# A change to a kernel

A Trainium2 kernel in raw Bass. Each change is traced through the code before it is run; then its result is given, and at the end why.

## The inputs

The reference program's inputs, by name, type and shape:

~~~text
x: float32 [2, 256, 512]
ctx_4096: float32 [2, 512, 512]
L0_attn_Wq: float32 [512, 512]
L0_attn_Wk: float32 [512, 128]
L0_attn_Wv: float32 [512, 128]
L0_attn_Wo: float32 [512, 512]
L0_xattn_Wq: float32 [512, 512]
L0_xattn_bq: float32 [512]
L0_xattn_Wk: float32 [512, 512]
L0_xattn_bk: float32 [512]
L0_ffn_w_gate: float32 [1376, 512]
L0_ffn_w_up: float32 [1376, 512]
L0_ffn_w_down: float32 [512, 1376]
~~~

## The kernel

This version passes the check below. Parts that the changes do not touch are left out, as marked.

~~~python
from contextlib import ExitStack
import numpy as np
import concourse.bass as bass
from concourse import mybir
F32 = mybir.dt.float32
F32R = mybir.dt.float32r
F16 = mybir.dt.float16
BF16 = mybir.dt.bfloat16
ALU = mybir.AluOpType
ACT = mybir.ActivationFunctionType
AX = mybir.AxisListType
P = 128
B, T, D = 2, 256, 512
TT = B * T // P
KD = D // P
HEADS, KV, DH = 32, 8, 16
GROUP = HEADS // KV
NG = B * KV
CTX = 512
PT = CTX // P
INNER = 1376
IT = 11
# ... lines 23 to 29 stand in the diff
INTER_SCALE = 1.0 / 16
def inner_rows(it):
    return P if it < IT - 1 else LAST
def decoder_layer(nc, x_d, ctx_d, ctxT_d, wqkv_d, wo_d, xwq_d, xwk_d, bq_d, bk_d,
                  gate_d, up_d, down_d, ident_d, mask_d, rope_d, out_d):
    stack = ExitStack()
    with stack:
        def sb(name, shape, dt=F32, where=stack):
            return where.enter_context(nc.sbuf_tensor(name, shape, dt))
# ... lines 39 to 43 left out
        def sem(name):
            return stack.enter_context(nc.semaphore(name))
        x = sb("x", [P, TT, D])
        xn = sb("xn", [P, 2, D])
# ... lines 48 to 64 left out
        wo, wo_r = sb_twice("wo", [P, KD, D])
        xwq, xwq_r = sb_twice("xwq", [P, KD, D])
# ... lines 67 to 84 left out
        wqkv_lo0 = sb("wqkv_lo0", [P, QKV], F32R, places)
        places.close()
        ctx_cols = sb("ctx_cols", [P, KD, T])
# ... lines 88 to 94 stand in the diff
        vaug = sb("vaug", [P, TT, KV, 2 * DH])
        stat = sb("stat", [P, 2, 6])
# ... lines 97 to 103 stand in the diff
        neground = sb("neground", [P, 1])
        mx = sb("mx", [P, 2, 2, 2, 2])
        mT = sb("mT", [2 * GROUP, 2, P], F32R)
        oT = sb("oT", [P, 2, T])
        rden = sb("rden", [P, 2, 2, GROUP])
        part = sb("part", [P, 3, 5])
# ... lines 110 to 124 left out
        raw = sb("raw", [P, IT * D], F32, raw_scope)
# ... lines 126 to 134 left out
        ks = sb("ks", [P, B, KV, T], F32R, early)
# ... lines 136 to 164 left out
        wqkv_lo1 = sb("wqkv_lo1", [P, QKV], F32R, places)
        places.close()
        ctx_tok[1] = sb("ctx_tok1", [P, 2, D])
# ... lines 168 to 173 stand in the diff
        wqkv_in = [sem(f"wqkv_in{k}") for k in range(KD)]
        const_in, xw_in, wo_in, raw_in = (
            sem("const_in"), sem("xw_in"), sem("wo_in"), sem("raw_in"))
        ones_placed, k_low_copied = sem("ones_placed"), sem("k_low_copied")
        k_placed, q_placed = [sem(f"k_placed{b}") for b in range(B)], [
            [sem(f"q_placed{b}{t}") for t in range(2)] for b in range(B)]
        ctxT_in, ctx_in = [sem(f"ctxT_in{b}") for b in range(B)], [sem(f"ctx_in{b}") for b in range(B)]
# ... lines 181 to 190 stand in the diff
        tab_ps, tab_sb, w_high, w_low = sem("tab_ps"), sem("tab_sb"), sem("w_high"), sem("w_low")
        qkv_ps, rope_read, roped_ready = sem("qkv_ps"), sem("rope_read"), sem("roped_ready")
        hi_ready, lo_ready = sem("hi_ready"), sem("lo_ready")
        vT_sb, v_ps, v_sb = sem("vT_sb"), sem("v_ps"), sem("v_sb")
        side_full = [sem(f"side_full{s}") for s in range(4)]
        side_read = [sem(f"side_read{s}") for s in range(4)]
        column_ps, column_read = sem("column_ps"), sem("column_read")
        split_hi, split_lo, evacuated_hi = sem("split_hi"), sem("split_lo"), sem("evacuated_hi")
        smax_ps, max_done, mT_ps, m_sb = sem("smax_ps"), sem("max_done"), sem("mT_ps"), sem("m_sb")
        sT_ps, exp_done, causal_done = sem("sT_ps"), sem("exp_done"), sem("causal_done")
        pv_ps, pv_sb, oT_ps, norm_done = sem("pv_ps"), sem("pv_sb"), sem("oT_ps"), sem("norm_done")
# ... lines 202 to 243 left out
        def wait_whole(eng, w, c):
            if (w, c) in POOL_CHUNKS:
                eng.wait_ge(pool_whole, POOL_CHUNKS.index((w, c)) + 1)
# ... lines 247 to 282 stand in the diff
                 ("g", 1, 1), ("low", "ctx", 0), ("ffn", 4), ("high", "ctx", 2), ("high", "ctx", 3),
                 ("xs", 2), ("low", "ctx", 1), ("low", "ctx", 2), ("xs", 3), ("low", "ctx", 3), ("xpT", 2),
# ... lines 285 to 292 stand in the diff
            return ps[:, bank_of, T:T + 1]
        def column_no(piece):
            return [COLUMN_AT[n] for n in COLUMNS].index(piece) + 1
        def beside(it, slot):
            return BESIDE[it][slot]
        in_bank = ("u", "a", "c", "cc", "wo", "xT", "g", "xs", "xpT", "xo")
        SIDE_BANKS = (6, 7, 1, 0)
        side_at, used = {}, [0] * len(SIDE_BANKS)
# ... lines 301 to 311 left out
        def side_bank(*piece):
            return ps[:, SIDE_BANKS[side_at[piece][0]], :]
        def wait_side(eng, *piece):
            s, n = side_at[piece]
            eng.wait_ge(side_full[s], n + 1)
        def wait_side_read(eng, *piece):
# ... lines 318 to 323 stand in the diff
        def wait_split(eng, name):
            eng.wait_ge(split_lo, 1 + max(n for n, s in enumerate(SPLITS) if s[0] == name))
        def low_part(name):
            return split[name][2]
        def side_done(*piece):
            return side_read[side_at[piece][0]]
        def whole(eng, unit, w, c):
# ... lines 331 to 339 left out
        def _(sp):
            def load_x(t):
                b, q = divmod(t, 2)
                sp.dma_start(x[:, t, :], x_d[b, q * P:(q + 1) * P, :]).then_inc(x_in[t], 16)
            for t in range(TT):
                load_x(t)
                if t == 1:
                    sp.dma_start(ident[:, :], ident_d).then_inc(ident_in, 16)
            for k in range(KD):
# ... lines 349 to 361 stand in the diff
                    if not high:
                        sp.wait_ge(k_low_copied, b + 1)
                    for c in copies:
                        for o in range(2):
                            src = (roped_hi if high else roped_lo)[:, 0, o, b * T:(b + 1) * T]
                            sp.dma_start(ks[2 * c + o:P:8, b, :, :].bitcast(F32), src.bitcast(F32)
                                         ).then_inc(k_placed[b], 16)
            def scatter_q(pair, b, o):
                if o == 0 and pair == 1:
                    sp.wait_ge(q_zeroed[b], 1)
                for high, copies in ((True, (0, 1)), (False, (2,))):
                    sp.wait_ge(hi_ready if high else lo_ready, 2 * pair + o + (3 if high else 1))
# ... lines 374 to 394 left out
            for i in range(NG):
# ... lines 396 to 398 left out
                if i == 6:
                    for b in range(B):
                        for t in range(2):
                            sp.wait_ge(q_placed[b][t], 16 * 6)
                    sp.dma_start(wo[:, :, :], wo_d.rearrange("(k p) n -> p k n", p=P)).then_inc(wo_in, 16)
                if i == CTX_LOAD:
                    sp.wait_ge(sT_ps, KV)
                    load_context(0)
# ... lines 407 to 413 stand in the diff
                        lo = k * INNER // D
                        hi = min((k + 1) * INNER // D, IT - 1)
                        sp.dma_start(raw[:, lo * D:hi * D].rearrange("p (k n) -> p k n", k=hi - lo),
                                     down_d[lo * P:hi * P, :].rearrange("(k p) n -> p k n", p=P)
                                     ).then_inc(raw_in, 16)
                        if k == KD - 1:
                            sp.dma_start(raw[0:LAST, (IT - 1) * D:IT * D], down_d[(IT - 1) * P:INNER, :]
                                         ).then_inc(raw_in, 16)
            sp.wait_ge(sT_ps, NG)
            load_context(1)
            for t in range(TT):
                b, q = divmod(t, 2)
                sp.wait_ge(out_ready, t + 1)
                sp.dma_start(out_d[b, q * P:(q + 1) * P, :], x[:, t, :]).then_inc(out_stored, 16)
            sp.wait_ge(out_stored, 16 * TT)
        @block.gpsimd
        def _(pool):
            nc.gpsimd.memset(neghalf[:, :], -0.5).then_inc(consts_set, 1)
            nc.gpsimd.memset(ones[:, :], 1.0).then_inc(consts_set, 1)
            nc.gpsimd.memset(vaug[:, :, :, DH:2 * DH], 1.0).then_inc(consts_set, 1)
            pool.wait_ge(consts_set, 3)
            def root(n):
# ... lines 436 to 445 stand in the diff
            pool.wait_ge(const_in, 16 * 4)
            for c in range(2):
                for z in range(2):
                    nc.gpsimd.tensor_copy(angles[:, c, :, z, :, :], rope[:, :, c, 8 * c:8 * c + 8].unsqueeze(
                        3).broadcast_to([P, 2, 8, 8])).then_inc(angles_set, 1)
            root(2)
            root(3)
            for n in range(3 * KD):
                kind, k = divmod(n, KD)
                pool.wait_ge(w_high, n + 1)
                for to, w, high in zip(packed(kind, low_weights(k)), loaded(kind, wqkv[:, k, :]), packed(kind, wqkv_hi[:, k, :])):
                    ins = nc.gpsimd.tensor_tensor(to, w, high.bitcast(F32), ALU.subtract)
                ins.then_inc(w_low, 1)
            pool.wait_ge(const_in, 16 * 4)
            pool.wait_ge(ident_in, 16)
            nc.gpsimd.tensor_copy(identb[:, :], ident[:, :]).then_inc(bkbc_set, 1)
# ... lines 462 to 469 stand in the diff
                        whole(pool, nc.gpsimd, *piece[1:])
                    if piece[0] in ("wo", "xo"):
                        root(norm_no(1 if piece[0] == "wo" else 2, piece[1]))
            for it in range(NG + 4):
                i = it - 2
                if 0 <= i < NG:
# ... lines 476 to 486 left out
        def _(act):
            act.dma_start(rope[:, :, :, :], rope_d).then_inc(const_in, 16)
            act.dma_start(maskf[:, :], mask_d).then_inc(const_in, 16)
            act.dma_start(bqk[:, 0, :], bq_d).then_inc(const_in, 16)
            act.dma_start(bqk[:, 1, :], bk_d).then_inc(const_in, 16)
            def tile_T(t):
# ... lines 493 to 503 stand in the diff
                for to, w in zip(packed(kind, wqkv_hi[:, k, :]), loaded(kind, wqkv[:, k, :])):
                    ins = nc.scalar.copy(to, w)
                ins.then_inc(w_high, 1)
            def high_keys(b):
                cols = slice(b * T, (b + 1) * T)
                act.wait_ge(roped_ready, 2 * b + 2)
                for to in (slice(0, 64), slice(64, P)):
                    nc.scalar.copy(roped_hi[to, 0, :, cols], turned[0:64, 0, :, cols]).then_inc(hi_ready, 1)
            def copy_low_keys(b):
                cols = slice(b * T, (b + 1) * T)
# ... lines 514 to 520 left out
            def high_roped(pair, o):
                act.wait_ge(roped_ready, 2 * pair + o + 3)
                if pair == 2:
                    for b in range(B):
                        act.wait_ge(k_placed[b], 16 * 6)
# ... lines 526 to 533 stand in the diff
                nc.scalar.activation(to, raw[0:rows, at:at + n], ACT.Abs,
                                     accum_out=part[0:rows, w, c:c + 1]).then_inc(abs_done, 1)
            def ternary(w, c):
# ... lines 537 to 540 left out
                nc.scalar.activation(tern_target(w)[0:rows, at:at + n], raw[0:rows, at:at + n], ACT.Sign,
                                     bias=neground[0:rows, :]).then_inc(tern_ready, 1)
            def xattn_prob(t):
# ... lines 544 to 546 left out
                nc.scalar.activation(xprob[:, t % 2, :], side_bank("xs", t), ACT.Exp, bias=xnb[:, t:t + 1],
                                     scale=D ** -0.5, accum_out=xsum[:, t:t + 1]).then_inc(side_done("xs", t), 1)
# ... lines 549 to 555 left out
            def ffn_high(n):
# ... lines 557 to 560 left out
                nc.scalar.copy(in_hi[0:r, n % 3, :], inter[0:r, n % 2, :]).then_inc(in_hi_ready, 1)
            def side(pieces):
                for piece in pieces:
                    kind, arg = piece[0], piece[1:]
                    if kind == "high":
                        name, k = arg
# ... lines 567 to 573 stand in the diff
                    if kind in ("a", "cc", "g", "xpT"):
                        wait_side(act, *piece)
                    if kind == "a":
                        m, half = arg
                        nc.scalar.copy(amat[:, m, half * T:(half + 1) * T], side_bank(*piece)[:, 0:T]
# ... lines 579 to 586 stand in the diff
                        ternary(*arg)
                    elif piece in EVACUATED:
                        if kind == "cc":
# ... lines 590 to 615 left out
                    elif kind == "g":
                        b, half = arg
# ... lines 618 to 625 left out
                    elif kind == "xpT":
                        t = arg[0]
                        nc.scalar.copy(xprobT[:, t % 2, :, :], side_bank(*piece).rearrange("p (k q) -> p k q", k=PT)
                                       ).then_inc(side_done(*piece), 1)
                    elif kind == "ffn":
# ... lines 631 to 633 left out
            act.wait_ge(consts_set, 3)
            nc.scalar.mul(neground[:, :], neghalf[:, :], 2.0 * ROUND).then_inc(neground_set, 1)
# ... lines 636 to 652 stand in the diff
            high_weights(2, 0)
            high_weights(2, 1)
# ... lines 655 to 693 left out
        def _(dve):
# ... lines 695 to 701 left out
            def stats(n):
                s = n % 4
                link(nc.vector.bn_stats(stat[:, n % 2, :], x[:, tile_of(n), :]))
                link(nc.vector.bn_aggr(mv[:, s, :], stat[:, n % 2, :]))
                if n >= TT:
                    dve.wait_ge(rstd_ready, n - 1)
                nc.vector.tensor_scalar(veps[:, s:s + 1], mv[:, s, 1:2], EPS, None, ALU.add).then_inc(var_ready, 1)
# ... lines 709 to 715 stand in the diff
                dve.wait_ge(xnT_high, t + 1)
                cols = slice(t * P, (t + 1) * P)
                nc.vector.tensor_tensor(xnT_lo[:, :, cols], bank(t).rearrange("p (k q) -> p k q", k=KD),
                                        xnT_hi[:, :, cols].bitcast(F32), ALU.subtract).then_inc(xnT_low, 1)
            def turn(src, to, to_sin, rows, blocks):
                for c, out in ((0, to), (1, to_sin)):
                    nc.vector.tensor_tensor(out, src, tab[0:rows, c, :].unsqueeze(1).broadcast_to([rows, blocks, T]),
                                            ALU.mult).then_inc(rope_read, 1)
            def rotate_keys(b):
                dve.wait_ge(qkv_ps, b + 1)
                dve.wait_ge(tab_sb, 1)
                cols = slice(b * T, (b + 1) * T)
# ... lines 728 to 733 left out
            def low_keys(b):
                cols = slice(b * T, (b + 1) * T)
# ... lines 736 to 738 left out
            def rotate(pair):
# ... lines 740 to 750 left out
                nc.vector.tensor_tensor(cos[:, 1, :], cos[:, 1, :], sin[:, 0, :], ALU.add).then_inc(roped_ready, 1)
            def low_roped(pair):
                s = pair % 2
                for o in range(2):
                    dve.wait_ge(hi_ready, 2 * pair + o + 3)
                    if pair == 2 and o == 0:
                        for b in range(B):
# ... lines 758 to 776 stand in the diff
            low_keys(1)
            rotate(1)
# ... lines 779 to 781 left out
            nc.vector.tensor_tensor_reduce(stat[:, 0, 0:KD], bqk[:, 0, :], bqk[:, 1, :], 1.0, 0.0,
                                           ALU.mult, ALU.add, dotp[:, :]).then_inc(dot_ready, 1)
# ... lines 784 to 787 left out
                nc.vector.tensor_scalar(scl[:, w:w + 1], column(("sum", w)), 1.0 / (D * INNER), None,
                                        ALU.mult).then_inc(column_read, 1)
# ... lines 790 to 795 left out
            def add_self(t):
                wait_side(dve, "wo", t)
                nc.vector.tensor_tensor(x[:, t, :], x[:, t, :], side_bank("wo", t), ALU.add
                                        ).then_inc(side_done("wo", t), 1)
                wait_side_read(dve, "wo", t)
                stats(norm_no(1, t))
            def before(layer, t):
                n = norm_no(layer, t) - 2
                if n >= TT:
                    wait_side(dve, "xT", 1 + (n - TT) % 4 // 2, tile_of(n))
                else:
# ... lines 807 to 813 stand in the diff
                    wait_side(dve, "xpT", t - 2)
                link(nc.vector.tensor_tensor_reduce(xprob[:, t % 2, :], xn[:, norm_no(1, t) % 2, :], ubc[:, :], 1.0,
                                                    0.0, ALU.mult, ALU.add, xr[:, t:t + 1]))
                link(nc.vector.tensor_tensor(xr[:, t:t + 1], xr[:, t:t + 1], cvec[:, KD:KD + 1], ALU.add))
            def x_bias(t):
                c = slice(t, t + 1)
                wait_side(dve, "xs", t)
                link(nc.vector.tensor_reduce(xmx[:, c], side_bank("xs", t), AX.X, ALU.max))
                link(nc.vector.tensor_tensor(xmx[:, c], xmx[:, c], xr[:, c], ALU.add))
                link(nc.vector.tensor_tensor(xnb[:, c], xr[:, c], xmx[:, c], ALU.subtract))
                nc.vector.tensor_scalar(xnb[:, c], xnb[:, c], D ** -0.5, None, ALU.mult).then_inc(xnb_ready, 1)
# ... lines 825 to 828 left out
                nc.vector.scalar_tensor_tensor(out=x[:, t, :], in0=side_bank("xo", t), scalar=xrs[:, t:t + 1],
                                               in1=x[:, t, :], op0=ALU.mult, op1=ALU.add
                                               ).then_inc(side_done("xo", t), 1)
# ... lines 832 to 839 left out
            def ffn(n):
# ... lines 841 to 880 left out
            def take_column(piece):
                dve.wait_ge(column_ps, column_no(piece))
                if piece[0] == "dot":
                    nc.vector.tensor_copy(cvec[:, KD:KD + 1], column(piece)).then_inc(column_read, 1)
                    return
                scale_of(piece[1])
                if piece[1] == 2:
                    link(nc.vector.tensor_tensor(out_scale[:, 0:1], scl[:, 0:1], scl[:, 1:2], ALU.mult))
                    link(nc.vector.tensor_scalar(out_scale[:, 1:2], out_scale[:, 0:1], scl[:, 2:3],
                                                 1.0 / INTER_SCALE, ALU.mult, ALU.mult))
            def side(pieces):
                for piece in pieces:
                    kind, arg = piece[0], piece[1:]
                    if kind == "low":
                        name, k = arg
                        dve.wait_ge(split_hi, SPLITS.index(arg) + 1)
                        whole_chunk = split[name][0][:, k, :]
                        nc.vector.tensor_tensor(low_part(name)[:, k, :], whole_chunk,
                                                split[name][1][:, k, :].bitcast(F32), ALU.subtract
                                                ).then_inc(split_lo, 1)
                    elif piece in EVACUATED:
                        low_parts(piece)
                    elif kind == "c":
                        wait_side(dve, *piece)
                        row = crow[:, :, :]
                        nc.vector.tensor_tensor(row, side_bank(*piece)[:, 0:KD * 32].rearrange("p (k r) -> p k r", k=KD),
                                                fold[:, :].unsqueeze(1).broadcast_to([P, KD, 32]),
                                                ALU.mult).then_inc(side_done(*piece), 1)
                        wait_side_read(dve, *piece)
                        nc.vector.tensor_reduce(cvec[:, 0:KD], row, AX.X, ALU.add).then_inc(c_ready, 1)
                    elif kind == "part":
                        sum_parts(*arg)
                    elif kind == "whole":
                        whole(dve, nc.vector, *arg)
                    elif kind == "wo":
                        add_self(*arg)
                    elif kind == "n2":
                        cross_input(*arg)
                    elif kind == "xs":
                        x_bias(*arg)
                    elif kind == "xo":
                        add_cross(*arg)
                    elif kind == "n3":
                        normalise(norm_no(2, arg[0]), lambda: before(2, arg[0]))
                    elif kind == "hl":
                        h_low(arg[0])
                    elif kind == "ffn":
                        ffn(*arg)
            dve.wait_ge(consts_set, 3)
            for it in range(NG + 4):
                i = it - 4
                if 0 <= i < NG:
# ... lines 933 to 936 left out
                    for q in range(2):
                        nc.vector.tensor_tensor(
# ... lines 939 to 941 left out
                            ALU.mult).then_inc(norm_done, 1)
                i = it
                if i < NG:
# ... lines 945 to 947 left out
                    nc.vector.tensor_reduce(mx[:, i % 2, :, :, 0], bank(2).rearrange("p (z h k) -> p z h k", z=2, h=2),
                                            AX.X, ALU.max).then_inc(max_done, 1)
                    nc.vector.tensor_reduce(mx[:, i % 2, :, :, 1],
# ... lines 951 to 966 stand in the diff
            def transpose_tile(to, src):
                for k in range(KD):
# ... lines 969 to 978 stand in the diff
                for c in range(2):
                    for q in range(2):
                        at = slice(c * T + q * P, c * T + (q + 1) * P)
                        mm = nc.tensor.transpose(ps[:, 6, at], angles[:, c, q, :, :, :].rearrange(
                            "p z d s -> p (z d s)"), ident[:, :])
                mm.then_inc(tab_ps, 1)
            def keys_high(b):
                cols = slice(b * T, (b + 1) * T)
# ... lines 987 to 995 left out
            def keys_low(b):
                cols = slice(b * T, (b + 1) * T)
                for k in range(KD):
                    pe.wait_ge(w_low, k + 1)
                    for o in range(2):
                        mm = nc.tensor.matmul(ps[:, 4 + b, o * T:(o + 1) * T],
# ... lines 1002 to 1004 left out
            def project(pair):
# ... lines 1006 to 1010 left out
                for o in range(2):
                    out = bank(PAIR_BANK[pair] + o)
                    cols = slice((2 * pair + o) * P, (2 * pair + o + 1) * P)
# ... lines 1014 to 1018 left out
                    for k in range(KD):
                        pe.wait_ge(w_low, KD * pair + k + 1)
                        mm = nc.tensor.matmul(out, low_weights(k)[:, cols], xnT_hi[:, k, :], start=False,
                                              stop=(k == KD - 1))
                    mm.then_inc(qkv_ps, 1)
            def values_T():
                pe.wait_ge(vT_sb, 2)
                for t in range(TT):
                    for half in range(2):
                        mm = nc.tensor.transpose(ps[:, 3, t * P + 64 * half:t * P + 64 * half + 64],
                                                 vT[64:P, t // 2, half, t % 2 * P:(t % 2 + 1) * P],
                                                 ident[64:P, 64:P])
                mm.then_inc(v_ps, 1)
            def three_passes(to, left, left_lo, right, right_lo):
                for k in range(KD):
                    for n, (lhs, rhs) in enumerate(((left, right), (left, right_lo), (left_lo, right))):
# ... lines 1035 to 1060 stand in the diff
                                mm = nc.tensor.matmul(
                                    to[32 * j:32 * j + 32, 0:KD * 32].rearrange("p (m r) -> p m r", m=KD),
                                    bqbc[:, k, 0:32],
                                    xwk[:, k, :].rearrange("p (m j r) -> p j m r", m=KD, r=32)[:, j],
                                    start=(k == 0), stop=(k == KD - 1), tile_position=(0, 32 * j))
                    elif kind == "cc":
                        t = arg[0]
                        pe.wait_ge(norm_done, 2 * KV * (t // 2 + 1))
                        mm = transpose_tile(to, ctx_tok[t // 2][:, t % 2, :])
                    elif kind == "wo":
# ... lines 1071 to 1073 left out
                        cols = slice(t % 2 * P, (t % 2 + 1) * P)
                        if t >= 2:
                            wait_split(pe, "wo")
                            mm = three_passes(to, lambda k: ctx_cols1[0][:, k, cols],
                                              lambda k: ctx_cols1[1][:, k, cols],
                                              lambda k: split["wo"][1][:, k, :], lambda k: low_part("wo")[:, k, :])
                        for k in range(KD if t < 2 else 0):
                            mm = nc.tensor.matmul(to, ctx_cols[:, k, cols], wo[:, k, :],
                                                  start=(k == 0), stop=(k == KD - 1))
                    elif kind == "xT":
                        n = norm_no(*arg)
                        pe.wait_ge(xn_ready, xn_count(n))
                        mm = transpose_tile(to, xn[:, n % 2, :])
                    elif kind == "g":
                        b, half = arg
# ... lines 1089 to 1093 left out
                        for j in range(2):
                            m = 2 * half + j
                            for k in range(KD):
                                mm = nc.tensor.matmul(to[:, j * T:(j + 1) * T], amat[:, k, m * P:(m + 1) * P],
                                                      xnT[:, k, b * T:(b + 1) * T],
                                                      start=(k == 0), stop=(k == KD - 1))
                    elif kind == "xs":
# ... lines 1101 to 1105 left out
                        cols = slice(t % 2 * P, (t % 2 + 1) * P)
                        if b == 1:
                            wait_split(pe, "ctxT")
                            mm = three_passes(to, lambda k: gT1_hi[:, k, cols], lambda k: gT1_lo[:, k, cols],
# ... lines 1110 to 1137 left out
            def ffn_up(n):
                b, it = divmod(n, IT)
                r = inner_rows(it)
                cols = slice(it * P, it * P + r)
# ... lines 1142 to 1152 left out
                for w, where, ready in ((gate_q, 0, gate_ps), (up_q, 2, up_ps)):
                    if n >= 2 and where == 2:
                        pe.wait_ge(inter_ready, n - 1)
                    for k in range(KD):
                        for h in (h_hi, h_lo):
                            mm = nc.tensor.matmul(ps[0:r, where + n % 2, 0:T], w[:, k, cols],
# ... lines 1159 to 1161 left out
            def ffn_down(n):
# ... lines 1163 to 1169 left out
                for q in range(2):
                    for half in (in_hi, in_lo):
                        mm = nc.tensor.matmul(bank(4 + q), half[0:r, n % 3, q * P:(q + 1) * P],
# ... lines 1173 to 1175 left out
                    mm.then_inc(down_ps, 1)
            pe.wait_ge(consts_set, 2)
            def keep_busy(n):
                for _ in range(n):
                    nc.tensor.matmul(bank(7, P), ones[:, :], ones[:, :], start=True, stop=True)
            for _ in range(WARM_UP):
                nc.tensor.matmul(bank(7), ones[:, :], ones[:, :].unsqueeze(1).broadcast_to([P, 4, P]),
# ... lines 1183 to 1195 stand in the diff
            keys_low(1)
            project(1)
            values_T()
# ... lines 1199 to 1201 left out
            def scores_by_query(i):
# ... lines 1203 to 1222 left out
                def late(z, h):
                    nc.tensor.matmul(ps[:, z, h * T:(h + 1) * T], qs[rows[z], b, s + h, P:T],
                                     ks[rows[z], b, g, :], start=False, stop=True, skip_group_check=True)
                nc.tensor.matmul(bank(2).rearrange("p (h k) -> p h k", h=4), identb[:, :],
                                 tri.broadcast_to([P, 4, P]), start=True, stop=False, skip_group_check=True)
                mask_late(1)
                early(0, 0)
# ... lines 1230 to 1237 stand in the diff
                pe.wait_ge(first_rows, i + 1)
                early(1, 0)
                early(1, 1).then_inc(smax_ps, 1)
            def maxima_T(i):
                pe.wait_ge(max_done, 2 * (i + 1))
                nc.tensor.transpose(ps[0:2 * GROUP, 0, 0:P], mx[:, i % 2, :, :, :].rearrange("p z h q -> p (z h q)"),
                                    ident[:, :]).then_inc(mT_ps, 1)
# ... lines 1245 to 1273 left out
            def weighted_values(i):
# ... lines 1275 to 1286 left out
                for h in range(GROUP):
                    j = h % 2 * 2 + h // 2
                    mm = nc.tensor.matmul(ps[32 * h:32 * h + 32, 7, P:T], vaug[:, 2 * b + 1, g, :],
                                          prob[:, i % 2, 4 * T + j * P:4 * T + (j + 1) * P], start=False,
                                          stop=True, tile_position=(0, 32 * h))
                mm.then_inc(pv_ps, 1)
            def output_T(i):
                pe.wait_ge(pv_sb, i + 1)
                for q in range(2):
# ... lines 1296 to 1308 stand in the diff
                side_products(beside(it, 1))
# ... lines 1310 to 1322 stand in the diff
    import concourse.bacc as _bacc
    from concourse.bass_utils import run_bass_kernel_spmd as _run
    a = {k: np.asarray(v) for k, v in inputs.items()}
# ... lines 1326 to 1349 left out
~~~

## The check

Each version is built for the chip and then run in the instruction-level simulator with its race detector on. The run must end, and the outputs must be finite and agree with the reference within bounds. A version can fail by a data race, a semaphore race, a deadlock, NaN or inf, wrong values, a read of memory that it has not written, or a refusal by the build. The simulator fills memory that was never written with NaN and refuses most reads of bytes that still belong to an earlier tile.

## Change 1, to the kernel above

~~~diff
--- before.py
+++ after.py
@@ -23,7 +23,7 @@
 LAST = INNER - (IT - 1) * P
 QK = (HEADS + KV) * DH
 QKV = QK + KV * DH
-WARM_UP = 3
+WARM_UP = 4
 MASKED = -1.0e30
 EPS = 1e-5
 ROUND = 1.5 * 2.0 ** 23
@@ -88,7 +88,6 @@
         crow = sb("crow", [P, KD, 32])
         ubc = sb("ubc", [P, D])
         bqk = sb("bqk", [P, 2, KD])
-        bkbc = sb("bkbc", [P, KD, P])
         bqbc = sb("bqbc", [P, KD, 32])
         dotp = sb("dotp", [P, 1])
         cvec = sb("cvec", [P, KD + 1])
@@ -97,7 +96,6 @@
         mv = sb("mv", [P, 4, 2])
         veps = sb("veps", [P, 4])
         rstd = sb("rstd", [P, 4])
-        shift = sb("shift", [P, 4])
         neghalf = sb("neghalf", [P, 1])
         ones = sb("ones", [P, P])
         fold = sb("fold", [P, 32])
@@ -168,6 +166,7 @@
         gT0 = sb("gT0", [P, KD, T])
         xprob = sb("xprob", [P, 2, CTX])
         xprobT = sb("xprobT", [P, 2, PT, P])
+        bkq, bkq_term = xprob[:, 0, :], xprob[:, 1, :]
         ps = stack.enter_context(nc.psum_tensor("ps", [P, 8, D], F32))
         x_in = [sem(f"x_in{t}") for t in range(TT)]
         ident_in = sem("ident_in")
@@ -181,10 +180,11 @@
         m_placed = [sem("m_placed0"), sem("m_placed1")]
         out_stored = sem("out_stored")
         consts_set, bkbc_set, k_zeroed = sem("consts_set"), sem("bkbc_set"), sem("k_zeroed")
+        bkq_set = sem("bkq_set")
+        up_in = [sem(f"up_in{k}") for k in range(KD)]
         q_zeroed = [sem("q_zeroed0"), sem("q_zeroed1")]
         dot_ready, c_ready, neground_set = sem("dot_ready"), sem("c_ready"), sem("neground_set")
         var_ready, rstd_ready, xn_ready = sem("var_ready"), sem("rstd_ready"), sem("xn_ready")
-        shift_ready, xn_act = sem("shift_ready"), sem("xn_act")
         first_rows, second_rows = sem("first_rows"), sem("second_rows")
         xnT_ps, xnT_high, xnT_low = sem("xnT_ps"), sem("xnT_high"), sem("xnT_low")
         angles_set = sem("angles_set")
@@ -247,36 +247,36 @@
             else:
                 eng.wait_ge(dve_whole, DVE_CHUNKS.index((w, c)) + 1)
         def xn_count(n):
-            return n + 1 if n < 2 else n - 1
+            return n + 1
         def norm_no(layer, t):
             return t if layer == 0 else TT + 4 * (t // 2) + 2 * (layer - 1) + t % 2
         BEFORE = [("a", 0, 0), ("a", 0, 1)]
         BESIDE = [
-            ([("part", 0)], [], [("u", 0)]),
-            ([("whole", 0, 0), ("whole", 0, 1)], [("whole", 0, 2), ("whole", 0, 3)], [("tern", 0, 0), ("u", 1)]),
-            ([], [], [("tern", 0, 1), ("a", 1, 0)]),
-            ([], [], [("tern", 0, 2), ("a", 1, 1)]),
-            ([], [], [("tern", 0, 3), ("a", 2, 0)]),
-            ([], [], [("c",)]),
-            ([], [], [("a", 2, 1)]),
-            ([], [], [("abs", 1, 0), ("a", 3, 0)]),
-            ([], [], [("abs", 1, 1), ("a", 3, 1)]),
-            ([], [("abs", 1, 2)], [("abs", 1, 3)]),
-            ([("part", 1)], [], []),
-            ([("whole", 1, 0), ("whole", 1, 1)], [("cc", 0)], [("tern", 1, 0), ("whole", 1, 2), ("whole", 1, 3)]),
-            ([("cc", 1)], [], [("tern", 1, 1), ("wo", 0), ("tern", 1, 2)]),
-            ([("wo", 1)], [], [("tern", 1, 3), ("n2", 0)]),
-            ([("xT", 1, 0), ("n2", 1)], [("xT", 1, 1)], [("high", "wo", 0)]),
-            ([("g", 0, 0), ("low", "wo", 0), ("high", "wo", 1)], [],
-             [("g", 0, 1), ("low", "wo", 1), ("high", "wo", 2), ("low", "wo", 2), ("high", "wo", 3), ("low", "wo", 3)]),
-            ([("xs", 0), ("abs", 2, 0)], [("abs", 2, 1)], [("xs", 1), ("abs", 2, 2)]),
-            ([("xpT", 0), ("abs", 2, 3)], [("abs", 2, 4)], [("xpT", 1), ("xo", 0)]),
-            ([("part", 2), ("n3", 0), ("xo", 1)], [], [("xT", 2, 0)]),
-            ([("n3", 1), ("hl", 0), ("whole", 2, 0), ("tern", 2, 0)], [("cc", 2)],
-             [("xT", 2, 1), ("hl", 1), ("whole", 2, 1), ("whole", 2, 2), ("tern", 2, 1), ("whole", 2, 3),
+            ([], [], [("a1", 1, 0)]),
+            ([("part", 0)], [], [("a", 1, 0)]),
+            ([("whole", 0, 0), ("whole", 0, 1)], [], [("tern", 0, 0), ("u",), ("whole", 0, 2), ("whole", 0, 3)]),
+            ([], [], [("a1", 1, 1), ("tern", 0, 1)]),
+            ([], [], [("a", 1, 1), ("tern", 0, 2)]),
+            ([], [], [("a", 2, 0), ("tern", 0, 3)]),
+            ([], [], [("a1", 2, 1)]),
+            ([], [], [("a", 2, 1), ("abs", 1, 0)]),
+            ([], [], [("a1", 3, 0), ("abs", 1, 1)]),
+            ([], [], [("a", 3, 0), ("abs", 1, 2)]),
+            ([], [("c",)], [("a", 3, 1), ("abs", 1, 3)]),
+            ([("cc", 0), ("part", 1)], [("cc", 1)], [("wo", 0)]),
+            ([("whole", 1, 0), ("whole", 1, 1)], [],
+             [("tern", 1, 0), ("wo", 1), ("n2", 0), ("whole", 1, 2), ("whole", 1, 3)]),
+            ([("xT", 1, 0)], [], [("n2", 1), ("xT", 1, 1), ("tern", 1, 1), ("high", "wo", 0)]),
+            ([("g", 0, 0)], [], [("tern", 1, 2), ("g", 0, 1), ("low", "wo", 0), ("high", "wo", 1)]),
+            ([("xs", 0)], [], [("xs", 1), ("tern", 1, 3), ("low", "wo", 1), ("high", "wo", 2)]),
+            ([("low", "wo", 2)], [("xpT", 0)], [("xo", 0), ("xpT", 1), ("abs", 2, 0), ("abs", 2, 1)]),
+            ([("high", "wo", 3), ("n3", 0)], [("xo", 1), ("low", "wo", 3)], [("abs", 2, 2), ("xT", 2, 0)]),
+            ([("n3", 1)], [], [("cc", 2), ("hl", 0), ("abs", 2, 3), ("abs", 2, 4), ("xT", 2, 1), ("part", 2)]),
+            ([("hl", 1)], [("cc", 3)],
+             [("whole", 2, 0), ("tern", 2, 0), ("whole", 2, 1), ("whole", 2, 2), ("tern", 2, 1), ("whole", 2, 3),
               ("whole", 2, 4), ("tern", 2, 2)]),
         ]
-        AFTER = [("cc", 3), ("tern", 2, 3), ("wo", 2), ("tern", 2, 4), ("ffn", 0), ("n2", 2), ("wo", 3), ("ffn", 1),
+        AFTER = [("wo", 2), ("tern", 2, 3), ("tern", 2, 4), ("ffn", 0), ("n2", 2), ("wo", 3), ("ffn", 1),
                  ("xT", 1, 2), ("n2", 3), ("ffn", 2), ("high", "ctxT", 0), ("xT", 1, 3), ("high", "ctxT", 1),
                  ("low", "ctxT", 0), ("ffn", 3), ("low", "ctxT", 1), ("high", "ctxT", 2), ("high", "ctxT", 3),
                  ("g", 1, 0), ("low", "ctxT", 2), ("low", "ctxT", 3), ("high", "ctx", 0), ("high", "ctx", 1),
@@ -285,8 +285,8 @@
                  ("ffn", 5), ("xpT", 3), ("xo", 2), ("ffn", 6),
                  ("n3", 2), ("xo", 3), ("xT", 2, 2), ("hl", 2), ("ffn", 7), ("ffn", 8), ("n3", 3), ("ffn", 9),
                  ("xT", 2, 3), ("hl", 3)] + [("ffn", n) for n in range(10, 2 * IT + 2)]
-        COLUMN_AT = {0: ("sum", 0), 5: ("dot",), 10: ("sum", 1), 18: ("sum", 2)}
-        UP_LOADS, CTX_LOAD, DOWN_LOADS = {3: (0, 1), 5: (2, 3)}, 9, {12: (0, 1), 13: (2, 3)}
+        COLUMN_AT = {1: ("sum", 0), 6: ("dot",), 11: ("sum", 1), 18: ("sum", 2)}
+        UP_LOADS, CTX_LOAD, DOWN_LOADS = {3: (0, 1), 5: (2, 3)}, 9, {13: (0, 1), 15: (2, 3)}
         COLUMNS = sorted(COLUMN_AT)
         def column(piece):
             bank_of = 2 if piece == ("sum", 2) else 0
@@ -318,6 +318,7 @@
             s, n = side_at[piece]
             eng.wait_ge(side_read[s], n + 1)
         split = {"wo": (wo, xwq_r, wo_r), "ctxT": (ctxT[1], ctxT1_hi, ctxT1_r), "ctx": (ctx_n[1], ctx1_hi, ctx_n1_r)}
+        HALVED = [p for step in BESIDE for slot in step for p in slot if p[0] == "a1"]
         SPLITS = [p[1:] for p in [q for step in BESIDE for slot in step for q in slot] + AFTER if p[0] == "high"]
         EVACUATED = [p for p in [q for step in BESIDE for slot in step for q in slot] + AFTER
                      if p in (("cc", 2), ("cc", 3), ("g", 1, 0), ("g", 1, 1), ("xpT", 2), ("xpT", 3))]
@@ -349,13 +350,13 @@
                 sp.dma_start(wqkv[:, k, :], wqkv_d[k * P:(k + 1) * P, :]).then_inc(wqkv_in[k], 16)
             sp.dma_start(xwq[:, :, :], xwq_d.rearrange("(k p) n -> p k n", p=P)).then_inc(xw_in, 16)
             sp.dma_start(xwk[:, :, :], xwk_d.rearrange("(k p) n -> p k n", p=P)).then_inc(xw_in, 16)
+            raw_k = raw[:, 0:KD * INNER].rearrange("p (k n) -> p k n", k=KD)
+            sp.dma_start(raw_k, gate_d.rearrange("(k p) n -> p k n", p=P)).then_inc(raw_in, 16)
             sp.wait_ge(consts_set, 2)
-            sp.wait_ge(k_zeroed, 1)
+            sp.wait_ge(k_zeroed, 2)
             for z in range(2):
                 sp.dma_start(ks[64 * z + 6:64 * z + 7, :, :, :].bitcast(F32), ones[0:B * KV * T // P, :]
                              ).then_inc(ones_placed, 16)
-            raw_k = raw[:, 0:KD * INNER].rearrange("p (k n) -> p k n", k=KD)
-            sp.dma_start(raw_k, gate_d.rearrange("(k p) n -> p k n", p=P)).then_inc(raw_in, 16)
             def scatter_k(b):
                 for high, copies in ((True, (0, 2)), (False, (1,))):
                     sp.wait_ge(hi_ready if high else lo_ready, 2 * b + 2 if high else b + 1)
@@ -407,7 +408,7 @@
                 if i in UP_LOADS:
                     for k in UP_LOADS[i]:
                         sp.wait_ge(tern_ready, k + 1)
-                        sp.dma_start(raw_k[:, k, :], up_d[k * P:(k + 1) * P, :]).then_inc(raw_in, 16)
+                        sp.dma_start(raw_k[:, k, :], up_d[k * P:(k + 1) * P, :]).then_inc(up_in[k], 16)
                 if i in DOWN_LOADS:
                     for k in DOWN_LOADS[i]:
                         sp.wait_ge(tern_ready, CH[1] + k + 1)
@@ -436,10 +437,6 @@
                 pool.wait_ge(var_ready, n + 1)
                 s = slice(n % 4, n % 4 + 1)
                 nc.gpsimd.tensor_tensor(rstd[:, s], veps[:, s], neghalf[:, :], ALU.pow).then_inc(rstd_ready, 1)
-                if 2 <= n < TT:
-                    pool.wait_ge(rstd_ready, n + 1)
-                    nc.gpsimd.tensor_scalar(shift[:, s], mv[:, n, 0:1], rstd[:, s], -1.0, ALU.mult, ALU.mult
-                                            ).then_inc(shift_ready, 1)
             nc.gpsimd.memset(qs[:, 1, :, :].rearrange("p s q -> p (s q)").bitcast(F32), 0.0).then_inc(q_zeroed[1], 1)
             root(0)
             root(1)
@@ -462,8 +459,15 @@
             nc.gpsimd.tensor_copy(maskb[:, :], maskf[:, :]).then_inc(bkbc_set, 1)
             nc.gpsimd.tensor_copy(bqbc[:, :, :], bqk[:, 0, :].unsqueeze(2).broadcast_to([P, KD, 32])
                                   ).then_inc(bkbc_set, 1)
-            nc.gpsimd.tensor_copy(bkbc[:, :, :], bqk[:, 1, :].unsqueeze(2).broadcast_to([P, KD, P])
-                                  ).then_inc(bkbc_set, 1)
+            pool.wait_ge(xw_in, 32)
+            pool.wait_ge(w_low, 3 * KD)
+            nc.gpsimd.tensor_scalar(bkq, xwq[:, 0, :], bqk[:, 1, 0:1], None, ALU.mult).then_inc(bkq_set, 1)
+            for k in range(1, KD):
+                nc.gpsimd.tensor_scalar(bkq_term, xwq[:, k, :], bqk[:, 1, k:k + 1], None, ALU.mult
+                                        ).then_inc(bkq_set, 1)
+                pool.wait_ge(bkq_set, 2 * k)
+                nc.gpsimd.tensor_tensor(bkq, bkq, bkq_term, ALU.add).then_inc(bkq_set, 1)
+                pool.wait_ge(bkq_set, 2 * k + 1)
             def side(pieces):
                 for piece in pieces:
                     if piece[0] == "whole":
@@ -493,11 +497,6 @@
                 act.wait_ge(xnT_ps, t + 1)
                 nc.scalar.copy(xnT_hi[:, :, t * P:(t + 1) * P],
                                bank(t).rearrange("p (k q) -> p k q", k=KD)).then_inc(xnT_high, 1)
-            def normalise(t):
-                act.wait_ge(shift_ready, t - 1)
-                act.wait_ge(xnT_ps, t - 1)
-                nc.scalar.activation(xn[:, t % 2, :], x[:, t, :], ACT.Identity, bias=shift[:, t:t + 1],
-                                     scale=rstd[:, t:t + 1]).then_inc(xn_act, 1)
             def high_weights(kind, k):
                 if kind == 0:
                     act.wait_ge(wqkv_in[k], 16)
@@ -526,8 +525,10 @@
                 nc.scalar.copy(roped_hi[:, pair % 2, o, :], turned[:, pair % 2, o, :]).then_inc(hi_ready, 1)
             def sum_abs(w, c):
                 rows, at, n = chunks(w)[c]
-                if c == 0:
-                    act.wait_ge(raw_in, 16 * [1, 1 + KD, 2 + 2 * KD][w])
+                if w == 1:
+                    act.wait_ge(up_in[c], 16)
+                elif c == 0:
+                    act.wait_ge(raw_in, 16 * [1, 0, 2 + KD][w])
                 if w == 0 and c > 0:
                     act.wait_ge(abs_done, c)
                 to = up_q[:, KD - 1, :] if w == 0 else tern_target(w)[0:rows, at:at + n]
@@ -567,7 +568,7 @@
                         if name == "wo":
                             wait_side(act, "wo", 1)
                             wait_side(act, "a", KD - 1, 1)
-                            wait_side(act, "u", 1)
+                            wait_side(act, "u")
                         else:
                             act.wait_ge(ctxT_in[1] if name == "ctxT" else ctx_in[1], 16)
                         nc.scalar.copy(split[name][1][:, k, :], split[name][0][:, k, :]).then_inc(split_hi, 1)
@@ -579,8 +580,7 @@
                                        ).then_inc(side_done(*piece), 1)
                     elif kind == "u":
                         wait_side(act, *piece)
-                        cols = slice(arg[0] * T, (arg[0] + 1) * T)
-                        nc.scalar.copy(ubc[:, cols], side_bank(*piece)[:, 0:T]).then_inc(side_done(*piece), 1)
+                        nc.scalar.copy(ubc[:, :], side_bank(*piece)).then_inc(side_done(*piece), 1)
                     elif kind == "abs":
                         sum_abs(*arg)
                     elif kind == "tern":
@@ -636,17 +636,13 @@
             nc.scalar.mul(qs[:, 0, :, :].rearrange("p s q -> p (s q)"),
                           ones[:, 0:1].broadcast_to([P, HEADS // 2 * T]), 0.0).then_inc(q_zeroed[0], 1)
             tile_T(0)
-            high_weights(0, 0)
-            normalise(2)
             tile_T(1)
-            high_weights(0, 1)
-            normalise(3)
-            high_weights(0, 2)
+            for k in range(KD):
+                high_weights(0, k)
             tile_T(2)
-            high_weights(0, 3)
+            tile_T(3)
             act.wait_ge(tab_ps, 1)
             nc.scalar.copy(tab[:, :, :], bank(6).rearrange("p (c q) -> p c q", c=2)).then_inc(tab_sb, 1)
-            tile_T(3)
             for k in range(KD):
                 high_weights(1, k)
             high_keys(0)
@@ -709,7 +705,8 @@
             def normalise(n, transposed):
                 s = n % 4
                 dve.wait_ge(rstd_ready, n + 1)
-                transposed()
+                if transposed:
+                    transposed()
                 nc.vector.tensor_scalar(xn[:, n % 2, :], x[:, tile_of(n), :], mv[:, s, 0:1], rstd[:, s:s + 1],
                                         ALU.subtract, ALU.mult).then_inc(xn_ready, 1)
             def low_tile(t):
@@ -758,19 +755,26 @@
                             dve.wait_ge(k_placed[b], 16 * 6)
                     nc.vector.tensor_tensor(roped_lo[:, s, o, :], turned[:, s, o, :],
                                             roped_hi[:, s, o, :].bitcast(F32), ALU.subtract).then_inc(lo_ready, 1)
-            nc.vector.memset(ks[:, :, :, :].rearrange("p b g q -> p (b g q)").bitcast(F32), 0.0).then_inc(k_zeroed, 1)
+            def zero_keys(b):
+                nc.vector.memset(ks[:, b, :, :].rearrange("p g q -> p (g q)").bitcast(F32), 0.0).then_inc(k_zeroed, 1)
+            zero_keys(0)
             link(nc.vector.memset(part[:, :, :], 0.0))
             def start(t):
                 dve.wait_ge(x_in[t], 16)
                 stats(t)
             start(0)
             start(1)
-            normalise(0, lambda: None)
+            normalise(0, None)
+            normalise(1, None)
             start(2)
-            normalise(1, lambda: None)
+            low_tile(0)
             start(3)
-            for t in range(TT):
-                low_tile(t)
+            low_tile(1)
+            normalise(2, lambda: dve.wait_ge(xnT_ps, 1))
+            normalise(3, lambda: dve.wait_ge(xnT_ps, 2))
+            zero_keys(1)
+            low_tile(2)
+            low_tile(3)
             rotate_keys(0)
             low_keys(0)
             rotate_keys(1)
@@ -807,7 +811,7 @@
                     dve.wait_ge(xnT_ps, n + 1)
             def cross_input(t):
                 normalise(norm_no(1, t), lambda: before(1, t))
-                wait_side_read(dve, "u", 1)
+                wait_side_read(dve, "u")
                 dve.wait_ge(column_read, column_no(("dot",)))
                 dve.wait_ge(xn_ready, xn_count(norm_no(1, t)))
                 if t >= 2:
@@ -951,16 +955,21 @@
                                             ps[:, 0:2, :].rearrange("p z (h k) -> p z h k", h=2),
                                             AX.X, ALU.max).then_inc(max_done, 1)
                 side(beside(it, 0))
-                side(beside(it, 1) + beside(it, 2))
-                if it in COLUMN_AT:
-                    take_column(COLUMN_AT[it])
+                side(beside(it, 1))
                 i = it
                 if i < NG:
                     dve.wait_ge(mT_ps, i + 1)
+                    if it in COLUMN_AT:
+                        dve.wait_ge(column_ps, column_no(COLUMN_AT[it]))
                     if i >= 2:
                         dve.wait_ge(m_placed[i % 2], 32 * (i // 2))
                     nc.vector.tensor_scalar(mT[:, i % 2, :], ps[0:2 * GROUP, 0, 0:P], -1.0, None, ALU.mult
                                             ).then_inc(m_sb, 1)
+                if it in COLUMN_AT and it < NG:
+                    take_column(COLUMN_AT[it])
+                side(beside(it, 2))
+                if it in COLUMN_AT and it >= NG:
+                    take_column(COLUMN_AT[it])
             side(AFTER)
         @block.tensor
         def _(pe):
@@ -969,10 +978,7 @@
                     mm = nc.tensor.transpose(to[:, k * P:(k + 1) * P], src[:, k * P:(k + 1) * P], ident[:, :])
                 return mm
             def tile_T(t):
-                if t < 2:
-                    pe.wait_ge(xn_ready, t + 1)
-                else:
-                    pe.wait_ge(xn_act, t - 1)
+                pe.wait_ge(xn_ready, t + 1)
                 transpose_tile(bank(t), xn[:, t % 2, :]).then_inc(xnT_ps, 1)
             def tables_T():
                 pe.wait_ge(angles_set, 4)
@@ -1035,26 +1041,32 @@
                         mm = nc.tensor.matmul(to, lhs(k), rhs(k), start=(k == 0 and n == 0),
                                               stop=(k == KD - 1 and n == 2))
                 return mm
+            def wait_side_free(*piece):
+                s, n = side_at[piece]
+                if n >= 1:
+                    pe.wait_ge(side_read[s], n)
             def side_products(pieces):
                 for piece in pieces:
                     kind, arg = piece[0], piece[1:]
                     if piece in side_at:
-                        s, n = side_at[piece]
+                        s = side_at[piece][0]
                         to = side_bank(*piece)
-                        if n >= 1:
-                            pe.wait_ge(side_read[s], n)
+                        wait_side_free(*piece)
                     if kind in ("u", "a", "c"):
                         pe.wait_ge(xw_in, 32)
-                    if kind == "a":
+                    if kind == "a1":
+                        to = side_bank("a", *arg)
+                        wait_side_free("a", *arg)
+                    if kind in ("a", "a1"):
                         m, half = arg
-                        for k in range(KD):
+                        halved = ("a1", m, half) in HALVED
+                        for k in range(KD // 2 if halved and kind == "a" else 0, KD // 2 if kind == "a1" else KD):
                             mm = nc.tensor.matmul(to[:, 0:T], xwq[:, k, m * P:(m + 1) * P],
                                                   xwk[:, k, half * T:(half + 1) * T],
                                                   start=(k == 0), stop=(k == KD - 1))
                     elif kind == "u":
-                        for k in range(KD):
-                            mm = nc.tensor.matmul(to[:, 0:T], bkbc[:, k, :], xwq[:, k, arg[0] * T:(arg[0] + 1) * T],
-                                                  start=(k == 0), stop=(k == KD - 1))
+                        pe.wait_ge(bkq_set, 2 * KD - 1)
+                        mm = nc.tensor.matmul(to, ones[:, :], bkq, start=True, stop=True)
                     elif kind == "c":
                         for k in range(KD):
                             for j in range(P // 32):
@@ -1183,13 +1195,12 @@
                                  start=True, stop=True)
             pe.wait_ge(ident_in, 16)
             tile_T(0)
-            keep_busy(4)
+            keep_busy(1)
             tile_T(1)
-            keep_busy(4)
-            tile_T(2)
             tables_T()
             keep_busy(2)
             keys_high(0)
+            tile_T(2)
             tile_T(3)
             keys_low(0)
             keys_high(1)
@@ -1230,8 +1241,12 @@
                 late(1, 0)
                 early(0, 1).then_inc(first_rows, 1)
                 late(1, 1)
+                if i >= 4:
+                    output_T(i - 4)
                 if i >= 1:
                     pe.wait_ge(m_sb, i)
+                if i - 1 in COLUMN_AT:
+                    pe.wait_ge(column_read, column_no(COLUMN_AT[i - 1]))
                 mask_late(0)
                 late(0, 0)
                 late(0, 1)
@@ -1296,13 +1311,13 @@
                     mm = nc.tensor.transpose(ps[:, 7, T + q * P:T + (q + 1) * P], oT[:, i % 2, q * P:(q + 1) * P],
                                              ident[:, :])
                 mm.then_inc(oT_ps, 1)
-            pe.wait_ge(bkbc_set, 4)
+            pe.wait_ge(bkbc_set, 3)
             pe.wait_ge(consts_set, 3)
             for it in range(NG + 4):
-                if 0 <= it - 4 < NG:
-                    output_T(it - 4)
                 if it < NG:
                     scores_by_query(it)
+                elif it - 4 < NG:
+                    output_T(it - 4)
                 side_products(beside(it, 0))
                 if 0 <= it - 2 < NG:
                     scores_by_key(it - 2)
@@ -1310,13 +1325,10 @@
                 if 0 <= it - 3 < NG:
                     weighted_values(it - 3)
                 side_products(beside(it, 2))
+                if it < NG:
+                    maxima_T(it)
                 if it in COLUMN_AT:
-                    pe.wait_ge(max_done, 2 * min(it + 1, NG))
                     column_sum(COLUMN_AT[it])
-                if it < NG:
-                    if it in COLUMN_AT:
-                        pe.wait_ge(column_read, column_no(COLUMN_AT[it]))
-                    maxima_T(it)
             pe.wait_ge(norm_done, 2 * NG)
             side_products(AFTER)
 def kernel(**inputs):
~~~

### Trace

1. Hunks in order.
- Constants: WARM_UP goes 3 to 4.
- Buffers: `bkbc` and `shift` go; `bkq`/`bkq_term` become names for `xprob[:, 0/1, :]`.
- Semaphores: `bkq_set` and `up_in[k]` are new; `shift_ready` and `xn_act` go.
- `xn_count(n)` is n + 1.
- Schedule: `BESIDE`, `AFTER`, `COLUMN_AT`, `DOWN_LOADS` are rewritten; `HALVED` is new.
- SP: the gate load moves up, `k_zeroed` is awaited at 2, up loads use `up_in`.
- Pool: `shift` goes; the `bkq` products come in.
- ACT: its `normalise` goes, `sum_abs` waits change, `u` is a whole bank, the start is reordered.
- DVE: `normalise` may take None, `zero_keys` is split, the start is reordered, the mT copy moves before slot 2 of the loop.
- PE: `tile_T` waits, the `a1` half product, the one-matmul `u`, `output_T` inside `scores_by_query`, `maxima_T` before `column_sum`.

2. Start of the kernel, `xn` slots. Normalises 0 and 1 write slots 0 and 1. Normalise 2 waits `xnT_ps` 1 and normalise 3 waits `xnT_ps` 2, so each overwrites a slot after its transpose. PE waits `xn_ready` t + 1, giving 1, 2, 3, 4. DVE does `low_tile(0)` before normalise 2; that needs ACT's `tile_T(0)`, which needs only PE's first transpose. PE runs `keys_high(0)` before `tile_T(2)`, and ACT supplies all four `high_weights(0, k)` before its own `tile_T(2)`. In the printed lines no circle appears here.

3. Counts. `k_zeroed` gets one increment from each of two memsets, and SP waits 2. `raw_in` gets 1 from gate, then 4 + 1 from the down loads: 6 = `2 + KD`, the new wait for w == 2 in units of 16. Up chunk c is awaited on its own `up_in[c]`. `bkbc_set` now gets identb, maskb and bqbc, three, and PE waits 3. These agree.

4. `bkq`. Is it complete and free to be written? The first product makes `bkq_set` 1; for k = 1 the term makes 2 (wait 2) and the add makes 3 (wait 3); for k = 3 the add makes 7. PE waits `2 * KD - 1` = 7, then multiplies `ones` by `bkq`, which sums over partitions into all 512 columns, one bank. GpSimd operands are all in SBUF. `cross_input` later writes `xprob` after `wait_side_read(dve, "u")`, which comes after PE's read. Which earlier buffers share bytes with `xprob` depends on allocations left out; the wait on `w_low` 12 does establish that the readers of `wqkv` on ACT and Pool are finished. Nothing printed shows an overlap with a live buffer.

5. `a1`. For (1, 0), `a1` at it 0 does k = 0, 1 with `start` at k = 0; `a` at it 1 does k = 2, 3. No other side piece lies between the two halves; likewise rows 3 and 4, 6 and 7, 8 and 9. Per the Trainium skill's PSUM page, a second `first_mm` in the same bank and quadrant would break an open group, and none comes between them among the side pieces. Holds.

6. Bank 0. PE now issues `maxima_T(it)` and then `column_sum`. At it = 1 DVE waits `mT_ps` 2 and also `column_ps` 1 before reading bank 0, so the column matmul does not run against its read. PE waits `m_sb` and `column_read` before `mask_late(0)` of it = 2. At it = 11, part 1 is in slot 0, before DVE's wait. At it = 18, the column is taken after slot 2, where part 2 stands. No circle in these.

7. The new DVE order, for it < 16:
`side(beside(it, 0))`, `side(beside(it, 1))`, `dve.wait_ge(mT_ps, i + 1)`, mT copy, `side(beside(it, 2))`.
PE's order: `scores_by_query(it)`, slot 0, keys, slot 1, values, `side_products(beside(it, 2))`, then `maxima_T(it)`, the only increment of `mT_ps`.
So DVE's slot 2 starts only after PE has finished its own slot 2. The question is whether any PE piece in slot 2 needs a DVE piece of the same slot 2.

8. Rows one at a time.
- it = 0 to 10: PE has `a`, `a1`, `u` in slot 2; they need loads, Pool's `bkq_set`, and banks freed by ACT. `c`, freed by DVE, is in slot 1 of row 10, before the mT wait. No dependence on DVE's slot 2.
- it = 11: PE does `wo` 0 in slot 2; DVE's `add_self(0)` follows it after `maxima_T(11)`. Works.
- it = 12: PE does `wo` 1. If it reuses `wo` 0's bank, that read was in DVE's it = 11. DVE's `n2` 0 comes after `maxima_T(12)`. Works.
- it = 13: the row is `([("xT", 1, 0)], [], [("n2", 1), ("xT", 1, 1), ("tern", 1, 1), ("high", "wo", 0)])`. Here `n2` 1 is DVE's and `xT` 1 1 is PE's, both in slot 2.

9. Is row 13 counted correctly? Row 10 holds `("c",)`, row 11 holds `("part", 1)`, matching `COLUMN_AT` 11, row 12 holds `("whole", 1, 0)`, and row 13 begins with `xT` 1 0. The list has 20 rows, NG + 4. 13 < NG = 16, so the mT wait applies.

10. Values at it = 13. `norm_no(1, 1)` = 4 + 0 + 0 + 1 = 5, so PE's `pe.wait_ge(xn_ready, xn_count(n))` waits for 6. Normalises 0 to 3 gave 4, and `n2` 0 at it = 12 gave 5. The sixth increment is from `normalise(5)` in `cross_input(1)`, called by `elif kind == "n2"` in DVE's slot 2 of it = 13. Before that, DVE stands at `dve.wait_ge(mT_ps, 14)`. Transposes for it 0 to 12 have made 13. The fourteenth is `maxima_T(13)`, behind PE's blocked `xT`.

11. Can something else release either one? The printed ACT and Pool branches have no `n2` work, and `xn_ready` is raised in DVE's `normalise` only among printed lines, ACT's old normalise having used `xn_act`. In the kernel before, DVE ran `side(beside(it, 1) + beside(it, 2))` ahead of the mT wait, and its rows put `xT` in other slots, so this circle did not exist. Each engine runs its stream in program order, so neither can pass its wait.

12. Remaining rows. At it = 14, `g` 0 1 needs ACT's output and earlier DVE work. At it = 15, `xs` 1 may need the bank of `xs` 0, whose readers are DVE's slot 0 and ACT. From 16 on the mT wait is absent. Moving `output_T(i - 4)` behind the first score products keeps it after `maxima_T(i - 1)`, hence after DVE's earlier normalisation.

13. Weighing. Possible overlaps through hidden allocations stay unproven. The circle at it = 13 is certain on every schedule: PE waits `xn_ready` 6, DVE waits `mT_ps` 14, and each holds the other's increment. The forecast is that the run stops there in a deadlock.

Verdict before the run: it deadlocks (chance of passing: 3 in 100).

### Result

The version deadlocked.

~~~text
DeadlockException: Deadlock detected!
simulate(): machine quiescent with 53 timeline(s) still parked — deadlock:
  core 0 I-1133: parked on SemWait { wait: SyncWait { sync_type: semaphore, id: 177, ant_name: Some("mT_ps"), wait_mode: sem_ge_imm, wait_value: Some(14), wait_reg: None }, receive_overhead_ns: 11 }
  core 0 I-184: parked on SemWait { wait: SyncWait { sync_type: semaphore, id: 178, ant_name: Some("m_sb"), wait_mode: sem_ge_imm, wait_value: Some(14), wait_reg: None }, receive_overhead_ns: 0 }
  core 0 I-2324: parked on SemWait { wait: SyncWait { sync_type: semaphore, id: 143, ant_name: Some("xn_ready"), wait_mode: sem_ge_imm, wait_value: Some(6), wait_reg: None }, receive_overhead_ns: 29 }
~~~

## Trying a fix

Steps 9 and 10 found this fault: in row 13 DVE is parked on `mT_ps` 14 ahead of `("n2", 1)`, and PE on `xn_ready` 6 at `("xT", 1, 1)`, ahead of `maxima_T(13)`. The wait on `m_sb` 14 only follows from these two. `n2` 1 has to precede the mT wait.

~~~diff
--- before.py
+++ after.py
@@ -267,5 +267,5 @@
             ([("whole", 1, 0), ("whole", 1, 1)], [],
              [("tern", 1, 0), ("wo", 1), ("n2", 0), ("whole", 1, 2), ("whole", 1, 3)]),
-            ([("xT", 1, 0)], [], [("n2", 1), ("xT", 1, 1), ("tern", 1, 1), ("high", "wo", 0)]),
+            ([("xT", 1, 0)], [("n2", 1)], [("xT", 1, 1), ("tern", 1, 1), ("high", "wo", 0)]),
             ([("g", 0, 0)], [], [("tern", 1, 2), ("g", 0, 1), ("low", "wo", 0), ("high", "wo", 1)]),
             ([("xs", 0)], [], [("xs", 1), ("tern", 1, 3), ("low", "wo", 1), ("high", "wo", 2)]),
~~~

In slot 1 DVE raises `xn_ready` to 6 before it waits for `mT_ps` 14, so PE reaches `maxima_T(13)`. That normalise needs only `rstd_ready` 6, from Pool's root beside `wo` 1 of row 12, and `xnT_ps` 4. No other row below 16 shows such a pair, and `n2` takes no bank. What remains is a race or deadlock from row 14 on, through left-out bank and buffer rules, which the first stop may have hidden; passing is still likelier. Chance of passing: 77 in 100.

The patched version deadlocked.

~~~text
DeadlockException: Deadlock detected!
simulate(): machine quiescent with 25 timeline(s) still parked — deadlock:
  core 0 I-1239: parked on SemWait { wait: SyncWait { sync_type: semaphore, id: 174, ant_name: Some("evacuated_hi"), wait_mode: sem_ge_imm, wait_value: Some(1), wait_reg: None }, receive_overhead_ns: 7 }
  core 0 I-1241: parked on DeviceAcquire { device: Engine { engine: DVE, component: WAIT_STAGE }, role: OTHER, parts: DeviceParts { mask: 65535, mode: 0 } }
  core 0 I-1243: parked on DeviceAcquire { device: Engine { engine: DVE, component: WAIT_STAGE }, role: OTHER, parts: DeviceParts { mask: 65535, mode: 0 } }
  core 0 I-1245: parked on DeviceAcquire { device: Engine { engine: DVE, component: WAIT_STAGE }, role: OTHER, parts: DeviceParts { mask: 65535, mode: 0 } }
[cut]
~~~

### A second try, on top of the first

The run shows the first fault gone: `mT_ps` 14 and `xn_ready` 6 no longer appear. A second, hidden one now shows. The cut message parks an instruction on `evacuated_hi` 1; likely it is DVE's `low_parts` of the first entry of `EVACUATED`, `cc` 2, in slot 2 of row 18, since the instructions behind it queue for DVE. ACT evacuates `cc` 2 only after PE's transpose, and PE first waits `norm_done` 2 * KV * (2 // 2 + 1) = 32. DVE normalises i = it - 4 with two increments, so 32 comes from i = 15 at it = 19, after row 18; until then there are 30. The new row 18 set this off; `cc` 2 stood in row 19 before. `cc` 0 and `cc` 1 need 16, given at it = 11, their row. `cc` 2 must stand in row 19, and slot 1 ahead of `cc` 3 restores its old slot and keeps the order.

~~~diff
--- before.py
+++ after.py
@@ -272,6 +272,6 @@
             ([("low", "wo", 2)], [("xpT", 0)], [("xo", 0), ("xpT", 1), ("abs", 2, 0), ("abs", 2, 1)]),
             ([("high", "wo", 3), ("n3", 0)], [("xo", 1), ("low", "wo", 3)], [("abs", 2, 2), ("xT", 2, 0)]),
-            ([("n3", 1)], [], [("cc", 2), ("hl", 0), ("abs", 2, 3), ("abs", 2, 4), ("xT", 2, 1), ("part", 2)]),
-            ([("hl", 1)], [("cc", 3)],
+            ([("n3", 1)], [], [("hl", 0), ("abs", 2, 3), ("abs", 2, 4), ("xT", 2, 1), ("part", 2)]),
+            ([("hl", 1)], [("cc", 2), ("cc", 3)],
              [("whole", 2, 0), ("tern", 2, 0), ("whole", 2, 1), ("whole", 2, 2), ("tern", 2, 1), ("whole", 2, 3),
               ("whole", 2, 4), ("tern", 2, 2)]),
~~~

At it = 19 PE issues `output_T(15)` before slot 1 and DVE normalises i = 15 before its slots, so `norm_done` reaches 32 without any side piece. ACT can then evacuate `cc` 2 and DVE take its low part. The order of `EVACUATED` stays. The bank turns of `xT` 2 1 and `cc` 2 shift, by left-out rules; a race there or a third hidden fault in `AFTER` is the risk, smaller than the case for passing. Chance of passing: 77 in 100.

The patched version passed the check.

The run confirms that no deadlock remains with both patches, though not on a chip. It does not test the second hunk alone. The patch cures both circles and adds no wait. It gives up `n2` 1 in slot 2 and `cc` 2 beside row 18. Slot 0 of row 19 would also stand behind `output_T(15)`. The first forecast looked to left-out bank rules; the second fault was a printed count of `norm_done`. That `low_parts` waits `evacuated_hi` remains likely.

## Why change 1 failed

The deciding rule is that a wait can never pass when its increment lies behind it in a circle of waits. It comes from the code, and the Trainium skill's page on debugging hangs names unsatisfiable semaphore waits as a cause. Before the change DVE ran its slot 2 ahead of the mT wait.

The second fault obeys the same rule: a piece that needs the last head group's normalisation cannot stand in a row before the trip that does it, if DVE needs that piece to reach the trip. The old row 19 and `AFTER` kept `cc` 2 and `cc` 3 behind it.

A chip would hang too (not run).

The trace in hindsight. The forecast was right, by the real cause. Steps 7 to 10 decided it, and the counts at it = 13 hold; so do the 20 rows, `norm_no(1, 1)` = 5, `bkq_set` 7 and `raw_in` 6. Step 5's "No other side piece" is too wide as worded: `("part", 0)`, `("tern", 0, 1)` and `("abs", 1, 1)` do stand between the halves, and the step holds because none of these kinds is in `in_bank`.

Step 12 passed over rows 16 to 19 because the mT wait is absent there. It did not count `norm_done` for `cc` 2 in row 18, which was the second deadlock, hidden by the first. Its remark on `g` and step 4's doubt about what shares bytes with `xprob` rested on left-out lines. The failing runs do not settle them; the patched version keeps those lines and shows only that the checker accepts them.

To carry over. When a wait in one engine's loop is moved ahead of a slot of side work, check for each row whether the engine that signals that wait first runs a piece that needs, directly or through another engine, the side work now behind it, and count both semaphores at that trip. When a piece moves to an earlier row, count every semaphore it waits on at that row too, also in rows where the moved wait is absent.
